# A change to a kernel

A Trainium2 kernel in raw Bass. Each change is traced through the code before it is run; then its result is given, and at the end why.

## The inputs

From the reference program:

~~~python
kernel_name = 'mk_gnn_preln_d2_gnn_r32_42bebf'
_drawn_inputs = setup_inputs
def setup_inputs(seed: int=0):
    np.random.seed(seed)
    _w = jnp.asarray
    def _rec_inputs():
        import jax
        import jax.numpy as jnp
        _gk = jax.random.key(seed)
        x = -0.0002117 + 1 * jax.random.normal(jax.random.fold_in(_gk, 1), (3125, 256), jnp.float32)
        src = jax.random.randint(jax.random.fold_in(_gk, 2), (50000,), 0, 3125, jnp.int32)
        dst = jax.random.randint(jax.random.fold_in(_gk, 3), (50000,), 0, 3125, jnp.int32)
        _o = jnp.argsort(dst, stable=True)
        src = src[_o]
        dst = dst[_o]
        edge_type_8 = jax.random.randint(jax.random.fold_in(_gk, 13), (50000,), 0, 8, jnp.int32)
        return (x, src, dst, edge_type_8)
    x, src, dst, edge_type_8 = _rec_inputs()
    def _L0_gnn_setup():
        import jax, jax.numpy as jnp
        import numpy as np
        N = 3125
        E = 50000
        IN = 256
        OUT = 64
        H = 4
        SLOPE = 0.01
        key = jax.random.key(seed)
        k1, k2, k3, k4, k5 = jax.random.split(key, 5)
        h = jax.random.normal(k1, (N, IN), dtype=jnp.float32)
        W = jax.random.normal(k2, (H, OUT, IN), dtype=jnp.float32) * (1.0 / np.sqrt(IN))
        attn = jax.random.normal(k3, (H, 2 * OUT), dtype=jnp.float32) * (1.0 / np.sqrt(2 * OUT))
        edge_src = jax.random.randint(k4, (E,), 0, N, dtype=jnp.int32)
        edge_dst = jax.random.randint(k5, (E,), 0, N, dtype=jnp.int32)
        return {'h': h, 'W': W, 'attn': attn, 'edge_src': edge_src, 'edge_dst': edge_dst}
    _L0_gnn_all = _L0_gnn_setup()
    _L0_gnn_in = {k: v for k, v in _L0_gnn_all.items() if k in ('W', 'attn')}
    del _L0_gnn_all
    def _L1_gnn_setup():
        import jax, jax.numpy as jnp
        import numpy as np
        N_NODES = 50000
        N_EDGES = 25000
        D_IN = 256
        D_OUT = 256
        N_REL = 8
        key = jax.random.key(seed)
        k_x, k_ei, k_et, k_w = jax.random.split(key, 4)
        x = jax.random.normal(k_x, (N_NODES, D_IN), dtype=jnp.float32)
        edge_index = jax.random.randint(k_ei, (2, N_EDGES), 0, N_NODES, dtype=jnp.int32)
        edge_type = jax.random.randint(k_et, (N_EDGES,), 0, N_REL, dtype=jnp.int32)
        limit = float(np.sqrt(6.0 / (D_IN + D_OUT)))
        weight = jax.random.uniform(k_w, (N_REL, D_IN, D_OUT), dtype=jnp.float32, minval=-limit, maxval=limit)
        bias = jnp.zeros((D_OUT,), dtype=jnp.float32)
        return {'x': x, 'edge_index': edge_index, 'edge_type': edge_type, 'weight': weight, 'bias': bias}
    _L1_gnn_all = _L1_gnn_setup()
    _L1_gnn_in = {k: v for k, v in _L1_gnn_all.items() if k in ('weight', 'bias')}
    del _L1_gnn_all
    return {'x': x, 'src': src, 'dst': dst, 'edge_type_8': edge_type_8, 'L0_gnn_W': _L0_gnn_in['W'], 'L0_gnn_attn': _L0_gnn_in['attn'], 'L1_gnn_weight': _L1_gnn_in['weight'], 'L1_gnn_bias': _L1_gnn_in['bias']}
def setup_inputs(seed=0):
    import zlib
    import numpy as np
    out = dict(_drawn_inputs(seed))
    spreads = {'L1_gnn_bias': (0.0, 0.331)}
    factors = {}
    for name, (base, spread) in spreads.items():
        noise = np.random.default_rng([zlib.crc32(name.encode()), seed]).standard_normal(out[name].shape)
        drawn = base * np.exp(spread * noise) if base else spread * noise
        out[name] = jnp.asarray(drawn.astype(out[name].dtype))
    for name, factor in factors.items():
        out[name] = (out[name] * factor).astype(out[name].dtype)
    return out
~~~

## The kernel

This version passes the check below. Parts that the changes do not touch are left out, as marked.

~~~python
import concourse.bass as bass
from concourse import mybir
from contextlib import ExitStack
P = 128
N, E, D = 3125, 50000, 256
H, DH, R = 4, 64, 8
NB = -(-N // P)
NBP = NB + 1
EP, EC = 125, 400
CH, NCH = 100, 4
T = 17
NT = 416
TL = NT - (NB - 1) * T
TG = NT // NCH
ZW = D + 2 * H
ZC = D + 3 * H
MW = D + H
ZR = 4
K = 8
NBATCH = NT // K
RB = 4
# ... lines 22 to 29 stand in the diff
XB = (2, 3)
AB = 4
EPS = 1e-5
SLOPE = 0.01
NO_NODE = -200.0
# ... lines 35 to 45 stand in the diff
class Chain:
    def __init__(self, eng, sem):
        self.eng, self.sem, self.n, self.off = eng, sem, 0, 0
    def __call__(self, ins):
        ins.then_inc(self.sem, 1)
        self.n += 1
        self.eng.wait_ge(self.sem, self.off + self.n)
# ... lines 53 to 59 left out
def build(nc, x, src, dst, etype, w0, attn, w1, bias, out):
    f32, f16, bf16, i32, u16 = (mybir.dt.float32, mybir.dt.float16, mybir.dt.bfloat16, mybir.dt.int32,
                                mybir.dt.uint16)
    ALU, ACT, AX = mybir.AluOpType, mybir.ActivationFunctionType, mybir.AxisListType
    ds = bass.ds
    with ExitStack() as ctx:
        def sb(name, shape, dt=f32):
            return ctx.enter_context(nc.sbuf_tensor(name, shape, dt))
        def sem(name):
            return ctx.enter_context(nc.semaphore(name))
# ... lines 70 to 76 left out
        iota16 = sb("iota16", [P, NT], f16)
        pidx = sb("pidx", [P, 1])
# ... lines 79 to 87 stand in the diff
        before_p = sb("before_p", [P, P], f16)
        upto_p = sb("upto_p", [P, P], f16)
        before_t = sb("before_t", [P, NCH, EC], f16)
        part_b = sb("part_b", [32 + NB, NB], f16)
        pidx_32 = sb("pidx_32", [P, 1])
# ... lines 93 to 104 stand in the diff
        sall = sb("sall", [P, NB, 3 * H])
        mv = sb("mv", [P, NB, 2])
# ... lines 107 to 131 left out
        Hs = sb("Hs", [EP, S, NT + 2], f16)
        Ls = sb("Ls", [EP, S, 2, P], f16)
        Hs_i = Hs[:, :, :].rearrange("p k t -> p (k t)").bitcast(i32)
        e_nxt = Ls[:, :, :, :].rearrange("p k g n -> p (k g n)").bitcast(i32)[:, 0:EC]
        ti = sb("ti", [P, NB * T], i32)
        tj = sb("tj", [P, NT], i32)
        iota_i = tj
        pos = sb("pos", [EP, EC])
        hi16 = sb("hi16", [EP, EC], f16)
        hn16 = sb("hn16", [EP, EC], f16)
        drops = sb("drops", [EP, 1])
# ... lines 143 to 154 stand in the diff
        tiles_i = sb("tiles_i", [NB, 1], i32)
        tiles_f = sb("tiles_f", [NB, 1], f16)
        incl = sb("incl", [NB, 1])
        passed = sb("passed", [NB, NT], f16)
        base = sb("base", [32 + NB, EC], f16)
        base_i = Hs_i[0:NB, 0:EC]
        hi_d = Hs_i[0:EP, 0:EC]
        first_e = sb("first_e", [TG, NCH])
        first_i = sb("first_i", [TG, NCH], i32)
        tile_b = sb("tile_b", [TG, NCH])
# ... lines 165 to 171 stand in the diff
        idx1 = sb("idx1", [P, NT], i32)
        lof1 = sb("lof1", [P, NT + 2 * K])
        bt = [sb(f"bt{w}", [P, NT], i32) for w in range(2)]
        rows = sb("rows", [P, 2, T * P], f16)
# ... lines 176 to 181 left out
        bank = [ctx.enter_context(nc.psum_tensor(f"bank{i}", [P, 512], f32)) for i in range(8)]
        iota_ps = bank[5][:, 0:P]
        weights = bank[1][:, T * 6 * H:T * 7 * H].rearrange("p (k h) -> p k h", h=H)
        s_xlast, s_xpad, s_dst, s_edges, s_w0, s_attn, s_azero, s_w1, s_bias = (
            sem(n) for n in ("x_last_in", "x_pad", "targets_in", "edges_in", "w0_in", "attn_in", "attn_zeroed", "w1_in", "bias_in"))
        s_x = [sem(f"x_in{c}") for c in range(XC)]
        s_iota, s_const = sem("iota_made"), sem("consts_made")
        dve_own = sem("dve_own")
        def per_sort(name):
            return [sem(f"{name}{w}") for w in range(2)]
        s_oh, s_cnt, s_cntc, s_tot, s_tiles, s_incl, s_passed, s_bt, s_btc = (
            per_sort(n) for n in ("onehots_made", "counts_summed", "counts_copied", "totals_summed", "tiles_made",
                                  "incl_summed", "passed_made", "bt_summed", "bt_copied"))
# ... lines 195 to 201 stand in the diff
        s_first, s_firstc, s_slices, s_tl, s_tt = (
            sem(n) for n in ("first_summed", "first_made", "slices_in", "slices_local", "slices_turned"))
        s_keyrow, s_keyout = sem("key_rows_made"), sem("key_rows_stored")
        s_idx0 = sem("tiles_ready")
        s_sorting = sem("places_made")
        slow_own = sem("dve_own_in_general")
        s_wt, s_wtc, s_attnc = sem("w0_turned"), sem("w0_turned_copied"), sem("attn_spread")
        s_ident, s_placed, s_oh_again, s_cnt_again = (
            sem(n) for n in ("ident_made", "all_ranks_taken", "source_onehots_again", "source_counts_again"))
        s_var, s_std, s_ln = sem("var_ready"), sem("std_ready"), sem("ln_ready")
        s_h, s_hT, s_hTc, s_z, s_zc, s_zs = (
            sem(n) for n in ("h_ready", "h_turned", "h_turned_copied", "z_summed", "z_copied", "z_scores_copied"))
        s_zout = [sem(f"z_stored{r}") for r in range(ZR)]
        s_top, s_topa, s_sdm, s_acc0z = sem("top_ready"), sem("top_all_ready"), sem("sdm_ready"), sem("acc_zeroed")
        s_row = [sem(f"lof_rows_in{r}") for r in range(2)]
        s_row_first = [sem(f"first_lof_rows_in{r}") for r in range(2)]
        s_g = [sem(f"gathered{r}") for r in range(2)]
        s_OT, s_sd, s_ev, s_ex, s_msg, s_O, s_agg, s_fin0 = (
            sem(n) for n in ("onehot_turned", "scores_summed", "logits_ready", "weights_ready", "msg_ready", "onehot",
                             "agg_summed", "bucket_final"))
        s_var1, s_std1, s_ln1 = sem("var1_ready"), sem("std1_ready"), sem("ln1_ready")
        s_h1, s_hT1, s_hT1c = sem("h1_ready"), sem("h1_turned"), sem("h1_turned_copied")
        s_xt, s_xtc = sem("xt_summed"), sem("xt_copied")
        s_xtout = [sem(f"xt_stored{u}") for u in range(2)]
        s_g1 = [sem(f"gathered1_{j}") for j in range(RB * K // 4)]
        s_O1, s_agg1, s_acc1 = sem("onehot1"), sem("agg1_summed"), sem("agg1_taken")
        s_turn = sem("gather_turn")
        s_mfree, s_midx, s_min, s_mdiag, s_mspread = (
            sem(n) for n in ("max_free", "max_idx_copied", "max_rows_in", "max_onehots", "max_rows_spread"))
        s_gfree, s_gidx, s_gin, s_gO, s_gT, s_gTc, s_gsd, s_gev, s_gex, s_gmsg, s_gagg = (
            sem(n) for n in ("gen_free", "gen_idx_copied", "gen_rows_in", "gen_onehot", "gen_turned", "gen_turned_copied",
# ... lines 233 to 238 stand in the diff
            with eng.Fori(0, NB // 2) as i:
                for step in steps:
# ... lines 241 to 255 left out
        def _(sp):
            def columns(a):
                return a.rearrange("(p t) -> p t", t=EC)
            sp.dma_start(e_dst[:, :], columns(dst)).then_inc(s_dst, 16)
            for c in range(XC):
                at = slice(c * (NB - 1) // XC, (c + 1) * (NB - 1) // XC)
# ... lines 262 to 265 left out
            for a, (pad, arr) in enumerate(((key_pad, dst), (row_pad, src))):
                sp.dma_start(columns(pad[0:E]), columns(arr)).then_inc(s_key, 16)
                sp.dma_start(pad[E:E + P].rearrange("(a p) -> a p", a=1), pads[:, a, :]).then_inc(s_key, 16)
            for tile, arr in ((e_src, src), (e_typ, etype)):
                sp.dma_start(tile[:, :], columns(arr)).then_inc(s_edges, 16)
            sp.wait_ge(s_key, 64)
            sp.dma_start(e_nxt[:, :], columns(key_pad[1:E + 1])).then_inc(s_keyn, 16)
            sp.dma_start(bias_b[:, :], bias.rearrange("(a d) -> a d", a=1).to_broadcast((P, D))).then_inc(s_bias, 16)
            for b in range(NB):
                sp.wait_ge(s_zc, b + 1)
                sp.dma_start(z_table[b * P:(b + 1) * P, :], zst[:, b % ZR, 0:ZW]).then_inc(s_zout[b % ZR], 16)
            xt_v = xt_table.rearrange("(n r) d -> n (r d)", r=R)
            def store_xt(b):
                sp.wait_ge(s_xtc, 4 * b + 4)
                sp.dma_start(xt_v[b * P:(b + 1) * P, :], stage[:, b % 2, :]).then_inc(s_xtout[b % 2], 16)
            for b in range(2, NB):
# ... lines 282 to 288 stand in the diff
                    store_xt(b - 4)
            for b in range(NB - 4, NB):
                store_xt(b)
            out_v = out[0:full, :].rearrange("(b p) d -> p b d", p=P)
            for c in range(NB // FC):
                sp.wait_ge(s_fin, c + 1)
                n = min(FC, NB - 1 - c * FC)
                sp.dma_start(out_v[:, c * FC:c * FC + n, :], xs[:, c * FC:c * FC + n, :]).then_inc(s_out, 16)
            sp.dma_start(out[full:N, :], xs[0:rest, NB - 1, :]).then_inc(s_out, 16)
            sp.wait_ge(s_out, 16 * (NB // FC + 1))
        @block.gpsimd
        def _(pool):
            pool.iota(iota_i[:, :], pattern=[[1, NT]], base=0, channel_multiplier=0).then_inc(s_iota, 1)
# ... lines 302 to 321 left out
            with pool.If(pool.value_load(odd_it[0:1, 0:1], min_val=0, max_val=1) > 0):
                pool.wait_ge(s_cnt[1], 1)
                pool.memset(acc[:, :, :], 0.0).then_inc(s_acc0z, 1)
                for free, copied, landed_in in ((s_mfree, s_midx, s_min), (s_gfree, s_gidx, s_gin)):
                    with pool.Fori(0, NT) as t:
                        pool.wait_ge(free, t + 1)
                        pool.sem_inc(s_turn, 1)
                        pool.tensor_copy(idx_now[:, 0:1], idx1[:, ds(t, 1)]).then_inc(copied, 1)
                        pool.wait_ge(copied, t + 1)
                        pool.sem_inc(s_turn, 1)
# ... lines 332 to 335 left out
                    pool.sem_inc(s_turn, 1)
            pool.wait_ge(s_idx0, 1)
            for b in range(NB):
                if b >= 2:
                    pool.wait_ge(s_agg, b - 1)
                for k in range(tiles_in(b)):
                    q = b * T + k
                    pool.indirect_dma_start(
# ... lines 344 to 353 stand in the diff
                    G[:, t % (RB * K), 0:D], None, xt_table,
                    bass.IndirectOffsetOnAxis(ap=idx1[:, t:t + 1], axis=0),
                ).then_inc(s_g1[t % (RB * K) // 4], 16)
        @block.vector
        def _(dve):
# ... lines 359 to 367 left out
            def variance(at):
# ... lines 369 to 376 left out
                V.scalar_tensor_tensor(var[:, at], half[:, at], 0.25, var[:, at], ALU.mult, ALU.add).then_inc(s_var, 1)
            def scale_and_shift(at, call):
                dve.wait_ge(s_std, call)
                own(V.reciprocal(rstd[:, at], rstd[:, at]))
                V.scalar_tensor_tensor(nmr[:, at], mean[:, at], -1.0, rstd[:, at], ALU.mult, ALU.mult).then_inc(s_ln, 1)
            a, b_ = ti[0:EP, 0:EC], tj[0:EP, 0:EC]
            def digits(w, link):
                key = e_dst if w == 0 else e_src
                if w == 0:
                    link(V.tensor_copy(a, e_src[:, :]))
                else:
# ... lines 388 to 398 stand in the diff
                link(V.tensor_copy(hi16[:, :], tmp))
                for b in range(NB):
                    last = V.tensor_scalar(onehot_of[w][0:EP, b, :], hi16[:, :], float(b), None, ALU.is_equal)
                    if b % OH == OH - 1:
                        last.then_inc(made, 1)
            def copy_counts(summed, copied):
                dve.wait_ge(summed, 1)
# ... lines 406 to 416 left out
            def split_base(w, link):
# ... lines 418 to 421 left out
                V.tensor_tensor(base[32:32 + NB, :], bank[7][0:NB, 0:EC], base_i[:, :], ALU.subtract).then_inc(s_based[w], 1)
# ... lines 423 to 425 left out
            def ranks(w, b0, b1):
                for b in range(b0, b1):
                    dve.wait_ge(s_rank[w], b + 1)
                    if b:
                        dve.wait_ge(s_rankc[w], b)
                    V.copy_predicated(pos[:, :], onehot_of[w][0:EP, b, :].bitcast(u16),
                                      bank[RANK_BANKS[b % 3]][0:EP, 0:EC]).then_inc(s_rankc[w], 1)
            def places(w, link):
# ... lines 434 to 461 stand in the diff
            V.tensor_copy(iota[:, :], iota_i[:, 0:P])
            V.tensor_copy(tile_bucket, ti[0:NB, 0:NT])
# ... lines 464 to 466 left out
            V.sem_inc(s_ident, 1)
# ... lines 468 to 494 left out
            variance(slice(LN_CUT, NBP))
            V.memset(ones_f[:, :], 1.0)
            V.memset(zeros16[:, :], 0.0)
# ... lines 498 to 504 stand in the diff
            for c in range(NCH):
                own(V.tensor_scalar(pidx_c[:, c:c + 1], pidx[:, :], float(c * CH), None, ALU.add))
            dve.wait_ge(s_keyn, 16)
            own(V.tensor_scalar(b_, e_nxt[:, :], 7, None, ALU.logical_shift_right))
            own(V.tensor_copy(hn16[:, :], b_))
            own(V.tensor_tensor(pos[:, :], hn16[:, :], hi16[:, :], ALU.is_lt))
            V.tensor_reduce(drops[:, :], pos[:, :], AX.X, ALU.add).then_inc(s_drop, 1)
# ... lines 512 to 534 left out
            def onehots(numbers, lof, t0, into, n):
                return V.tensor_tensor(into, numbers.rearrange("p (a n) -> p a n", a=1).to_broadcast((P, n, P)),
                                       lof[:, ds(t0, n)].rearrange("p (k a) -> p k a", a=1).to_broadcast((P, n, P)),
                                       ALU.is_equal)
            def bucket_onehot(b):
                if b >= 2:
                    dve.wait_ge(s_agg, b - 1)
                n, at = tiles_in(b), b % 2 * T
# ... lines 543 to 574 left out
            with dve.If(dve.value_load(odd_it[0:1, 0:1], min_val=0, max_val=1) > 0):
                slow = Chain(dve, slow_own)
# ... lines 577 to 583 left out
                ranks(0, 0, NB)
                places(0, slow)
                V.sem_inc(s_sorting, 1)
# ... lines 587 to 593 stand in the diff
                with dve.Fori(0, NT) as t:
                    slow.enter(t, 4)
                    b = V.value_load(bt[0][0:1, ds(t, 1)], min_val=0, max_val=NB - 1)
                    V.tensor_scalar(O[:, 0, :], iota[:, :], lof1[:, ds(t, 1)], None, ALU.is_equal)
# ... lines 598 to 607 left out
                    V.sem_inc(s_mfree, 1)
# ... lines 609 to 648 left out
            own(V.tensor_tensor(sd3[:, :, 2, :], sd_left[:, :, :], sd3[:, :, 1, :], ALU.subtract))
            V.sem_inc(s_sdm, 1)
            own(V.tensor_copy(iota_ps, iota[:, :]))
# ... lines 652 to 658 stand in the diff
                sums = bank[1][:, 0:n * 6 * H].rearrange("p (k s c) -> p k s c", s=3, c=2 * H)
                dve.wait_ge(s_sd, b + 1)
                dve.wait_ge(s_g[b % 2], landed(b))
                own(V.tensor_tensor(lg[:, 0:n, :], g[:, :, D:ZW], sums[:, :, 0, :], ALU.add))
# ... lines 663 to 674 left out
            def columns(c0, c1):
                for c in range(c0, c1):
                    place_onehot(1, c, c % S, c - S + 1 if c >= S else None)
            def finish_bucket(b):
# ... lines 679 to 682 left out
                for h in range(H):
                    at = slice(h * DH, (h + 1) * DH)
                    last = V.scalar_tensor_tensor(xs[:, b, at], num[:, at], rden[:, h:h + 1], xs[:, b, at], ALU.mult, ALU.add)
                own(last)
                V.sem_inc(s_fin0, 1)
                own(V.bn_stats(stats[:, b, :], xs[:, b, :]))
                V.bn_aggr(mv[:, b, :], stats[:, b, :]).then_inc(s_var1, 1)
            def second_norm(b):
                dve.wait_ge(s_std1, b + 1)
                own(V.reciprocal(rstd[:, b:b + 1], rstd[:, b:b + 1]))
                V.scalar_tensor_tensor(nmr[:, b:b + 1], mv[:, b, 0:1], -1.0, rstd[:, b:b + 1], ALU.mult, ALU.mult).then_inc(s_ln1, 1)
# ... lines 694 to 717 stand in the diff
            def load_buckets(name, t0):
# ... lines 719 to 737 stand in the diff
                q = xs[:, ds(c * FC, FC), :]
                V.scalar_tensor_tensor(q, r, 0.0, q, ALU.max, ALU.add).then_inc(s_fin, 1)
        @block.scalar
        def _(act):
            A = nc.scalar
            def deviation(at, call):
                act.wait_ge(s_var, call)
                A.activation(rstd[:, at], var[:, at], ACT.Sqrt, bias=epst[:, 0:1]).then_inc(s_std, 1)
# ... lines 746 to 752 stand in the diff
                    act.dma_start(attn_sd[a * DH:(a + 1) * DH, s:s + 1],
                                  attn[0:1, s * DH:(s + 1) * DH].rearrange("a d -> d a")).then_inc(s_attn, 16)
            act.wait_ge(s_azero, 1)
            A.activation(rstd[:, 0:1], epst[:, 0:1], ACT.Sqrt)
            act.wait_ge(s_attn, 64)
            for j in range(2):
                for a in range(2):
                    at = slice(a * DH, (a + 1) * DH)
# ... lines 761 to 807 left out
            def weigh(b):
                n, at = tiles_in(b), b % 2 * T
                act.wait_ge(s_ev, b + 1)
                A.activation(weights[:, 0:n, :], ev[:, 0:n, :], ACT.Exp).then_inc(s_ex, 1)
                A.activation(G[:, at:at + n, D:MW], ev[:, 0:n, :], ACT.Exp).then_inc(s_ex, 1)
# ... lines 813 to 815 left out
            def deviation1(b):
                act.wait_ge(s_var1, b + 1)
                A.activation(rstd[:, b:b + 1], mv[:, b, 1:2], ACT.Sqrt, bias=epst[:, 0:1]).then_inc(s_std1, 1)
            def next_h(b):
                act.wait_ge(s_ln1, b + 1)
                if b >= 2:
                    act.wait_ge(s_hT1, b - 1)
                A.activation(hn[:, b % 2, :], xs[:, b, :], ACT.Relu, bias=nmr[:, b:b + 1], scale=rstd[:, b:b + 1]).then_inc(s_h1, 1)
            def copy_hT1(b):
                act.wait_ge(s_hT1, b + 1)
                if b >= 2:
                    act.wait_ge(s_xt, 4 * (b - 1))
                A.copy(hT[:, b % 2, :, :].rearrange("p j n -> p (j n)"), bank[4][:, 0:D]).then_inc(s_hT1c, 1)
            def copy_xt(b, c0, c1):
                if b >= 2 and c0 == 0:
                    act.wait_ge(s_xtout[b % 2], 16 * (b // 2))
                for c in range(c0, c1):
# ... lines 833 to 847 stand in the diff
                copy_hT1(b - 1)
                steps(c0 + 10, c1)
            b = NB - 1
            copy_xt(b - 1, 0, 2)
# ... lines 852 to 857 left out
            n = 2 * R
            bias_row = bias_b[:, :].rearrange("p (a d) -> p a d", a=1)
            A.copy(acc1[:, 0:n, :], bias_row.to_broadcast((P, n, D))).then_inc(s_acc1z, 1)
# ... lines 861 to 866 stand in the diff
            T_.sem_inc(s_hotu[0], S)
            def edges_of_buckets(w, made, summed):
                for b in range(NB):
                    if b % OH == 0:
                        pe.wait_ge(made, b // OH + 1)
# ... lines 872 to 874 left out
                last.then_inc(summed, 1)
            def totals(copied, summed):
# ... lines 877 to 879 left out
                last.then_inc(summed, 1)
# ... lines 881 to 906 left out
            def tiles_of_buckets(w):
                totals(s_cntc[w], s_tot[w])
                pe.wait_ge(s_tiles[w], 1)
                T_.matmul(bank[6][0:NB, 0:1], upto_p[0:NB, 0:NB], tiles_f[:, :], start=True, stop=True).then_inc(s_incl[w], 1)
# ... lines 911 to 915 left out
                T_.matmul(bank[6][:, 0:NT], ones16[0:NB, :], passed[:, :], start=True, stop=True).then_inc(s_bt[w], 1)
            def rank(w, b):
                if b >= 3:
                    pe.wait_ge(s_rankc[w], b - 2)
                o = bank[RANK_BANKS[b % 3]][0:EP, 0:EC]
# ... lines 921 to 939 stand in the diff
                last = T_.matmul(bank[7][0:TG, 8 + 2 * c:10 + 2 * c], later[:, c * TG:(c + 1) * TG], cntw[:, :], start=True, stop=True)
            last.then_inc(s_first, 1)
            pe.wait_ge(s_wtc, 1)
            turn_h(0)
            for b in range(NB):
# ... lines 945 to 947 left out
                if b == TURN_AT:
# ... lines 949 to 956 left out
                    T_.matmul(bank[7][:, 20:21], ones_f[0:NB, :], over[:, :], start=False, stop=True).then_inc(s_odds, 1)
            edges_of_buckets(1, s_oh[1], s_cnt[1])
            pe.wait_ge(s_odd, 1)
            with pe.If(pe.value_load(odd_it[0:1, 0:1], min_val=0, max_val=1) > 0):
# ... lines 961 to 964 left out
                for b in range(NB):
                    rank(0, b)
                pe.wait_ge(s_rankc[0], NB)
                open_sums(4)
# ... lines 969 to 975 stand in the diff
                    T_.matmul(bank[3][:, :], ones_f[:, :], O[:, 1:1 + H, :].rearrange("p h e -> p (h e)"),
                              start=True, stop=True).then_inc(s_mspread, 1)
                with pe.Fori(0, NT) as t:
                    pe.wait_ge(s_gO, t + 1)
                    T_.transpose(bank[2][:, 0:P], O[:, 0, :], ident[:, :]).then_inc(s_gT, 1)
                    pe.wait_ge(s_gTc, t + 1)
                    T_.matmul(bank[3][:, 0:2 * H], O[:, 1, :], sd_now[:, :], start=True, stop=True).then_inc(s_gsd, 1)
                    pe.wait_ge(s_gmsg, t + 1)
                    T_.matmul(bank[4][:, 0:MW], O[:, 0, :], G[:, 0, 0:MW], start=True, stop=True).then_inc(s_gagg, 1)
                edges_of_buckets(1, s_oh_again, s_cnt_again)
            tiles_of_buckets(1)
# ... lines 987 to 993 stand in the diff
                if b >= 1:
                    pe.wait_ge(s_ev, b)
# ... lines 996 to 999 left out
            def aggregate(b):
                n, at = tiles_in(b), b % 2 * T
# ... lines 1002 to 1004 left out
                    pe.wait_ge(s_fin0, b)
                for m, ks in enumerate(pieces(n)):
# ... lines 1007 to 1014 stand in the diff
                if b >= 1:
                    pe.wait_ge(s_hT1c, b)
# ... lines 1017 to 1019 left out
            def layer1_table(b):
                pe.wait_ge(s_hT1c, b + 1)
                for c in range(4):
                    if b * 4 + c >= 2:
                        pe.wait_ge(s_xtc, b * 4 + c - 1)
                    for q in range(2):
                        for j in range(2):
# ... lines 1027 to 1068 stand in the diff
    import numpy as _np
    import concourse.bacc as _bacc
    from concourse import mybir as _mybir
# ... lines 1072 to 1084 left out
~~~

## The check

Each version is built for the chip and then run in the instruction-level simulator with its race detector on. The run must end, and the outputs must be finite and agree with the reference within bounds. A version can fail by a data race, a semaphore race, a deadlock, NaN or inf, wrong values, a read of memory that it has not written, or a refusal by the build. The simulator fills memory that was never written with NaN and refuses most reads of bytes that still belong to an earlier tile. The race detector takes semaphore waits and drains, with what follows from them, as order. Queue order serves between TensorE's matmuls and transposes, except in the row-tile case below; on another engine it does not order a compute instruction's write after an earlier compute instruction's read, whatever the distance. It also counts as data races, when nothing orders them, two engines on one PSUM bank and 32-partition quadrant, reads included; two matmuls from different row tiles of one tiling mode into one bank and quadrant; and two Pool instructions in which different Q7 cores both read or both write the same 16 partitions, the cores being counted from each operand's start partition. A wait on an engine's compute instruction covers its earlier compute instructions. Most reads of SBUF or PSUM bytes last written under another tensor's name are refused, padding included.

## Change 1, to the kernel above

~~~diff
--- before.py
+++ after.py
@@ -22,8 +22,12 @@
 XC = 4
 FC = 5
 S = 10
+S2 = 8
+NA = 224
+LATE = 192
+LAG = 4
 RANK_BANKS = (4, 2, 3)
-RANKS_AHEAD = 13
+RANK_CUTS = (13, 19, NB)
 OH = 5
 TURN_AT = 15
 LN_CUT = 12
@@ -35,11 +39,11 @@
 NO_SCORE = -1e30
 MAX_SPREAD = 16.0
 assert EP * EC == E and CH * NCH == EC and E // P + NB <= NT < E // P + NB + 2 * K and NB % FC == 0 and NB % 2 == 1
-assert 0 < TL < T and EC % S == 0 and NB % OH == 0 and NBATCH % RB == 0 and RB * K <= 2 * T
+assert 0 < TL < T and EC % S == 0 and NB % OH == 0 and LATE % (RB * K) == 0 and LATE + 2 * K <= NA and S2 == K and NBATCH % RB == 0 and RB * K <= 2 * T
 def tiles_in(b):
     return T if b < NB - 1 else TL
 def columns_of(b):
-    return (0, 0) if b == 0 else ((b - 1) * EC // (NB - 1), b * EC // (NB - 1))
+    return (0, 0) if b < 2 else ((b - 2) * EC // (NB - 2), (b - 1) * EC // (NB - 2))
 def pieces(n):
     cuts = [0, (n + 2) // 3, (2 * n + 2) // 3, n]
     return [slice(a, b) for a, b in zip(cuts, cuts[1:])]
@@ -79,9 +83,9 @@
         pidx_c = sb("pidx_c", [P, NCH])
         ident = sb("ident", [P, P])
         ones16 = sb("ones16", [P, P], f16)
-        zeros16 = sb("zeros16", [P, NT + 1], f16)
+        zeros16 = sb("zeros16", [P, NT + 2], f16)
         ones_f = sb("ones_f", [P, P])
-        step16 = sb("step16", [P, NT + 1], f16)
+        step16 = sb("step16", [P, NT + 2], f16)
         tile_e = sb("tile_e", [TG, NCH])
         tile_e_i = sb("tile_e_i", [TG, NCH], i32)
         pads = sb("pads", [1, 2, P], i32)
@@ -93,12 +97,12 @@
         before_b = sb("before_b", [P, P], f16)
         G = sb("G", [P, 2 * T, ZW])
         G_flat = G[:, :, :].rearrange("p k z -> p (k z)")
-        U = sb("U", [P, 4 * R * D])
+        U = sb("U", [P, 2 * R * D + NB * EC // 2])
         w1s = U[:, 0:2 * R * D].rearrange("p (j r o) -> p j r o", j=2, r=R)
         stage = U[:, 2 * R * D:4 * R * D].rearrange("p (s n) -> p s n", s=2)
         acc = U[:, 0:NB * MW].rearrange("p (b m) -> p b m", m=MW)
         acc1 = U[:, 0:NB * D].rearrange("p (b d) -> p b d", d=D)
-        zst = U[:, 3 * R * D:3 * R * D + ZR * ZC].rearrange("p (s z) -> p s z", z=ZC)
+        zst = U[:, 0:ZR * ZC].rearrange("p (s z) -> p s z", z=ZC)
         xs = sb("xs", [P, NBP, D])
         hn = sb("hn", [P, 2, D])
         hT = sb("hT", [P, 2, 2, P])
@@ -143,12 +147,12 @@
         over = sb("over", [NB, 1])
         most = sb("most", [NB, 1])
         cntw = sb("cntw", [NB, 2])
-        plo = [G_flat[0:EP, 0:EC], sb("plo1", [EP, EC])]
-        nphi = [G_flat[0:EP, EC:2 * EC], sb("nphi1", [EP, EC])]
-        dig = [G_flat[0:EP, 2 * EC:4 * EC].rearrange("p (g t) -> p g t", g=2), sb("dig1", [EP, 2, EC])]
+        plo = [G_flat[0:EP, 0:EC], sb("plo1", [EP, EC + LAG])]
+        nphi = [G_flat[0:EP, EC:2 * EC], sb("nphi1", [EP, EC + LAG])]
+        dig = [G_flat[0:EP, 2 * EC:4 * EC].rearrange("p (g t) -> p g t", g=2), sb("dig1", [EP, 2, EC + LAG])]
         scratch = sb("scratch", [P, NB * EC // 2])
         onehot_d = scratch[:, :].bitcast(f16).rearrange("p (b t) -> p b t", t=EC)
-        onehot_s = U[:, 0:NB * EC // 2].bitcast(f16).rearrange("p (b t) -> p b t", t=EC)
+        onehot_s = U[:, 2 * R * D:2 * R * D + NB * EC // 2].bitcast(f16).rearrange("p (b t) -> p b t", t=EC)
         onehot_of = [onehot_d, onehot_s]
         O = scratch[:, 0:2 * T * P].rearrange("p (k n) -> p k n", n=P)
         cntT = sb("cntT", [P, NCH, NB], f16)
@@ -165,7 +169,7 @@
         keyT, rowT = (Hs_i[0:TG, n * NCH * P:(n + 1) * NCH * P].rearrange("p (c e) -> p c e", c=NCH) for n in range(2))
         keyF = keyT[:, :, :].bitcast(f32)
         rowF = rowT[:, :, :].bitcast(f32)
-        srt = sb("srt", [P, 2, NT + 1])
+        srt = sb("srt", [P, 2, NT + 2])
         tile_bucket, later = srt[0:NB, 1, 0:NT], srt[0:NB, 0, 0:NT]
         idx0 = sb("idx0", [P, NT], i32)
         lof0 = sb("lof0", [P, NT])
@@ -195,7 +199,8 @@
         s_base, s_based = per_sort("base_summed"), per_sort("base_split")
         s_rank, s_rankc, s_L, s_H, s_hotu, s_srt = (
             per_sort(n) for n in ("rank_summed", "rank_taken", "place_onehots", "tile_steps", "columns_sorted", "sort_summed"))
-        s_sorted1 = sem("tiles_sorted")
+        s_sorted1 = [sem(f"tiles_sorted{r}") for r in range(2)]
+        s_srt_late = sem("late_sort_summed")
         s_oht, s_cntt, s_cnttc, s_tott = sem("target_onehots"), sem("target_counts"), sem("target_counts_copied"), sem("target_totals")
         s_key, s_keyn, s_padk = sem("keys_padded"), sem("next_keys_in"), sem("pad_made")
         s_drop, s_over, s_odds, s_odd = sem("drops_counted"), sem("overflow_counted"), sem("odd_summed"), sem("odd_flag")
@@ -233,6 +238,8 @@
                              "gen_scores", "gen_logits", "gen_weights", "gen_msg", "gen_summed"))
         s_fin, s_out = sem("rows_final"), sem("out_stored")
         s_acc1z = sem("acc1_from_bias")
+        def steps_of(w, t):
+            return NA + 1 if w == 1 and t >= EC - LATE else NT + 2
         def row(t, b):
             return t[:, ds(b, 1), :].rearrange("p b d -> p (b d)")
         def buckets(eng, *steps):
@@ -282,7 +289,7 @@
                 sp.wait_ge(s_OT, b - 1)
                 load_rows(sp, b, s_row[b % 2])
                 if b == 2:
-                    sp.wait_ge(s_placed, 1)
+                    sp.wait_ge(s_sdm, 1)
                     for j in range(2):
                         sp.dma_start(w1s[:, j, :, :], w1[:, j * P:(j + 1) * P, :].rearrange("r p o -> p r o")).then_inc(s_w1, 16)
                 if b >= 4:
@@ -344,10 +351,12 @@
                         G[:, b % 2 * T + k, :], None, z_table,
                         bass.IndirectOffsetOnAxis(ap=idx0[:, q:q + 1], axis=0),
                     ).then_inc(s_g[b % 2], 16)
-            pool.wait_ge(s_sorted1, 1)
+            pool.wait_ge(s_sorted1[0], 1)
             pool.wait_ge(s_xtout[0], 16 * (NB // 2 + 1))
             pool.wait_ge(s_xtout[1], 16 * (NB // 2))
             for t in range(NT):
+                if t == NA:
+                    pool.wait_ge(s_sorted1[1], 1)
                 if t >= RB * K and t % K == 0:
                     pool.wait_ge(s_agg1, t - (RB - 1) * K)
                 pool.indirect_dma_start(
@@ -388,11 +397,11 @@
                     link(V.tensor_scalar(a, e_dst[:, :], 3, None, ALU.logical_shift_left))
                     link(V.tensor_tensor(a, a, e_typ[:, :], ALU.add))
                 link(V.tensor_scalar(b_, a, 4, None, ALU.logical_shift_right))
-                V.tensor_copy(dig[w][:, 0, :], b_)
+                V.tensor_copy(dig[w][:, 0, 0:EC], b_)
                 link(V.tensor_scalar(a, a, 15, 7, ALU.bitwise_and, ALU.logical_shift_left))
                 link(V.tensor_scalar(b_, key[:, :], P - 1, None, ALU.bitwise_and))
                 link(V.tensor_tensor(a, a, b_, ALU.add))
-                link(V.tensor_scalar(dig[w][:, 1, :], a, 1.0, None, ALU.add))
+                link(V.tensor_scalar(dig[w][:, 1, 0:EC], a, 1.0, None, ALU.add))
             def bucket_onehots(w, tmp, link, made):
                 key = e_dst if w == 0 else e_src
                 link(V.tensor_scalar(tmp, key[:, :], 7, None, ALU.logical_shift_right))
@@ -434,28 +443,34 @@
                 dve.wait_ge(s_rankc[w], NB)
                 link(V.tensor_copy(a, pos[:, :]))
                 link(V.tensor_scalar(b_, a, P - 1, None, ALU.bitwise_and))
-                V.tensor_copy(plo[w][:, :], b_)
+                V.tensor_copy(plo[w][:, 0:EC], b_)
                 link(V.tensor_scalar(a, a, 7, None, ALU.logical_shift_right))
-                link(V.tensor_scalar(nphi[w][:, :], a, -1.0, 0.5, ALU.mult, ALU.add))
+                link(V.tensor_scalar(nphi[w][:, 0:EC], a, -1.0, 0.5, ALU.mult, ALU.add))
             def place_onehot(w, t, slot, free):
                 if free is not None:
                     dve.wait_ge(s_hotu[w], free)
                 for g in range(2):
                     V.tensor_scalar(Ls[:, slot, g, :], iota16[0:EP, 0:P], plo[w][:, ds(t, 1)],
                                     dig[w][:, g, ds(t, 1)], ALU.is_equal, ALU.mult).then_inc(s_L[w], 1)
-            def sorted_tiles(w, banks, link):
-                dve.wait_ge(s_srt[w], 1)
+            def take_sums(banks, at, link):
                 for g in range(2):
-                    link(V.tensor_copy(srt[:, g, :], bank[banks + g][:, 0:NT + 1]))
+                    link(V.tensor_copy(srt[:, g, at], bank[banks + g][:, at]))
+            def add_sums(banks, at, link):
                 for g in range(2):
-                    link(V.tensor_tensor(srt[:, g, 0:NT], srt[:, g, 1:NT + 1], srt[:, g, 0:NT], ALU.subtract))
-                link(V.tensor_scalar(srt[:, 1, 0:NT], srt[:, 1, 0:NT], 0.5, None, ALU.mult))
-                link(V.tensor_scalar(ti[:, 0:NT], srt[:, 1, 0:NT], -1.0, 0.0, ALU.add, ALU.max))
-                link(V.tensor_scalar(srt[:, 1, 0:NT], srt[:, 1, 0:NT], 0.0, NO_NODE, ALU.is_equal, ALU.mult))
-                link(V.tensor_scalar(tj[:, :], ti[:, 0:NT], P - 1, None, ALU.bitwise_and))
-                V.tensor_tensor(lof1[:, 0:NT], srt[:, 1, 0:NT], tj[:, :], ALU.add)
-                link(V.tensor_scalar(ti[:, 0:NT], ti[:, 0:NT], 7, None, ALU.logical_shift_right))
-                link(V.scalar_tensor_tensor(idx1[:, :], srt[:, 0, 0:NT], 8.0, ti[:, 0:NT], ALU.mult, ALU.add))
+                    link(V.tensor_tensor(srt[:, g, at], srt[:, g, at], bank[banks + g][:, at], ALU.add))
+            def sorted_tiles(t0, t1, c0, link):
+                n, at = t1 - t0, slice(c0, c0 + t1 - t0)
+                out_at = slice(t0, t1)
+                for g in range(2):
+                    link(V.tensor_tensor(srt[:, g, at], srt[:, g, c0 + 1:c0 + n + 1], srt[:, g, at], ALU.subtract))
+                link(V.tensor_scalar(srt[:, 1, at], srt[:, 1, at], 0.5, None, ALU.mult))
+                link(V.tensor_scalar(ti[:, 0:n], srt[:, 1, at], -1.0, 0.0, ALU.add, ALU.max))
+                link(V.tensor_scalar(srt[:, 1, at], srt[:, 1, at], 0.0, NO_NODE, ALU.is_equal, ALU.mult))
+                link(V.tensor_scalar(tj[:, 0:n], ti[:, 0:n], P - 1, None, ALU.bitwise_and))
+                V.tensor_tensor(lof1[:, out_at], srt[:, 1, at], tj[:, 0:n], ALU.add)
+                link(V.tensor_scalar(ti[:, 0:n], ti[:, 0:n], 7, None, ALU.logical_shift_right))
+                link(V.scalar_tensor_tensor(idx1[:, out_at], srt[:, 0, at], 8.0, ti[:, 0:n], ALU.mult, ALU.add))
+            EARLY, LATER = (0, NA, 0), (NA, NT, NA + 1)
             dve.wait_ge(s_dst, 16)
             bucket_onehots(0, hi_d, own, s_oht)
             dve.wait_ge(s_iota, 4)
@@ -498,7 +513,12 @@
             V.memset(lof1[:, NT:NT + 2 * K], NO_NODE)
             V.memset(base[:, :], 0.0)
             V.memset(step16[:, 0:1], -1.0)
-            V.tensor_copy(step16[:, 1:NT + 1], iota_i[:, :])
+            V.tensor_copy(step16[:, 1:NA + 1], iota_i[:, 0:NA])
+            V.tensor_copy(step16[:, NA + 1:NT + 2], iota_i[:, NA - 1:NT])
+            for g in range(2):
+                V.memset(dig[1][:, g, EC:EC + LAG], 0.0)
+            V.memset(plo[1][:, EC:EC + LAG], 0.0)
+            V.memset(nphi[1][:, EC:EC + LAG], 0.0)
             V.tensor_copy(iota16[:, :], iota_i[:, :])
             scale_and_shift(slice(LN_CUT, NBP), 2)
             V.tensor_scalar(pidx_32[:, :], pidx[:, :], -32.0, None, ALU.add)
@@ -587,7 +607,10 @@
                 with dve.Fori(0, EC // S) as i:
                     for k in range(S):
                         place_onehot(0, i * S + k, k, i * S + (k + 1))
-                sorted_tiles(0, 4, slow)
+                dve.wait_ge(s_srt[0], 1)
+                take_sums(4, slice(0, NT + 2), slow)
+                sorted_tiles(*EARLY, slow)
+                sorted_tiles(*LATER, slow)
                 slow(V.memset(tmp_m[:, :, :], NO_SCORE))
                 dve.wait_ge(s_acc0z, 1)
                 V.sem_inc(s_mfree, 1)
@@ -652,7 +675,7 @@
             tiles_passed(1, own)
             split_base(1, own)
             bucket_of_tile(1)
-            ranks(1, 0, RANKS_AHEAD)
+            ranks(1, 0, RANK_CUTS[0])
             def logits(b):
                 n, at = tiles_in(b), b % 2 * T
                 g = G[:, at:at + n, :]
@@ -694,24 +717,28 @@
             for b in range(NB):
                 c0, c1 = columns_of(b)
                 logits(b)
-                if b >= 1:
+                if b >= 2:
                     columns(c0, c0 + 4)
                 if b + 1 < NB:
                     bucket_onehot(b + 1)
                 if b + 2 < NB:
                     bucket_turned(b + 2)
                 messages(b)
-                if b == 0:
-                    ranks(1, RANKS_AHEAD, NB)
+                if b >= 1:
+                    second_norm(b - 1)
+                if b < 2:
+                    ranks(1, RANK_CUTS[b], RANK_CUTS[b + 1])
+                else:
+                    columns(c0 + 4, c1)
+                if b == 1:
                     places(1, own)
                     V.sem_inc(s_placed, 1)
-                else:
-                    second_norm(b - 1)
-                    columns(c0 + 4, c1)
                 finish_bucket(b)
             second_norm(NB - 1)
-            sorted_tiles(1, 6, own)
-            V.sem_inc(s_sorted1, 1)
+            dve.wait_ge(s_srt[1], 1)
+            take_sums(6, slice(0, NT + 2), own)
+            sorted_tiles(*EARLY, own)
+            V.sem_inc(s_sorted1[0], 1)
             V.sem_inc(s_acc1, AB)
             for n in range(2):
                 onehots(iota_ps, lof1, n * K, O[:, n * K:(n + 1) * K, :], K).then_inc(s_O1, 1)
@@ -719,19 +746,37 @@
                 regs = [dve.alloc_register(f"bucket_{name}_{k}") for k in range(K)]
                 dve.load(regs, bt[1][0:1, ds(t0, K)])
                 return [dve.snap(r, donate=True, min_val=0, max_val=NB - 1) for r in regs]
+            def late_column(c, slot):
+                dve.wait_ge(s_hotu[1], c + (EC - S2 + 1))
+                for g in range(2):
+                    V.tensor_scalar(Ls[:, slot, g, :], iota16[0:EP, 0:P], plo[1][:, ds(c + (EC - LATE), 1)],
+                                    dig[1][:, g, ds(c + (EC - LATE), 1)], ALU.is_equal, ALU.mult).then_inc(s_L[1], 1)
+            def batch(name, first, i, s, late):
+                t0 = i * RB * K + (first + s * K)
+                at = (s + 2) % RB * K
+                onehots(iota_ps, lof1, t0 + 2 * K, O[:, at:at + K, :], K).then_inc(s_O1, 1)
+                buckets_of = load_buckets(f"{name}{s}", t0)
+                for k in range(K):
+                    b = buckets_of[k]
+                    dve.wait_ge(s_agg1, t0 + (k + 1))
+                    dve.wait_ge(s_acc1, t0 + (k + AB))
+                    r = acc1[:, ds(b, 1), :].rearrange("p b d -> p (b d)")
+                    V.tensor_tensor(r, r, bank[k % AB][:, 0:D], ALU.add).then_inc(s_acc1, 1)
+                    if late:
+                        late_column(t0 + (k + LAG), (k + LAG) % S2)
             dve.wait_ge(s_acc1z, 2)
-            with dve.Fori(0, NBATCH // RB) as i:
+            for c in range(LAG):
+                late_column(c, c)
+            with dve.Fori(0, LATE // (RB * K)) as i:
                 for s in range(RB):
-                    t0 = i * RB * K + s * K
-                    at = (s + 2) % RB * K
-                    onehots(iota_ps, lof1, t0 + 2 * K, O[:, at:at + K, :], K).then_inc(s_O1, 1)
-                    buckets_of = load_buckets(f"dve1{s}", t0)
-                    for k in range(K):
-                        b = buckets_of[k]
-                        dve.wait_ge(s_agg1, t0 + (k + 1))
-                        dve.wait_ge(s_acc1, t0 + (k + AB))
-                        r = acc1[:, ds(b, 1), :].rearrange("p b d -> p (b d)")
-                        V.tensor_tensor(r, r, bank[k % AB][:, 0:D], ALU.add).then_inc(s_acc1, 1)
+                    batch("early", 0, i, s, True)
+            dve.wait_ge(s_srt_late, 1)
+            add_sums(6, slice(NA + 1, NT + 2), own)
+            sorted_tiles(*LATER, own)
+            V.sem_inc(s_sorted1[1], 1)
+            with dve.Fori(0, (NT - LATE) // (RB * K)) as i:
+                for s in range(RB):
+                    batch("late", LATE, i, s, False)
             dve.wait_ge(s_acc1, NT + AB)
             with dve.Fori(0, NB // FC) as c:
                 r = acc1[:, ds(c * FC, FC), :]
@@ -746,7 +791,8 @@
             def tile_step(w, t, slot, free):
                 if free is not None:
                     act.wait_ge(s_hotu[w], free)
-                A.activation(Hs[:, slot, 0:NT + 1], step16[0:EP, :], ACT.Sign, bias=nphi[w][:, ds(t, 1)]).then_inc(s_H[w], 1)
+                n = steps_of(w, t)
+                A.activation(Hs[:, slot, 0:n], step16[0:EP, 0:n], ACT.Sign, bias=nphi[w][:, ds(t, 1)]).then_inc(s_H[w], 1)
             act.dma_start(w_rows[:, :, :], w0.rearrange("(j a) o d -> (a o) j d", a=2)).then_inc(s_w0, 16)
             for a in range(2):
                 for s in range(2):
@@ -833,15 +879,17 @@
                     act.wait_ge(s_xt, b * 4 + c + 1)
                     A.copy(stage[:, b % 2, c * 512:(c + 1) * 512], bank[XB[c % 2]][:, :]).then_inc(s_xtc, 1)
             weigh(0)
+            weigh(1)
+            deviation1(0)
+            next_h(0)
+            copy_hT1(0)
             act.wait_ge(s_placed, 1)
-            for b in range(1, NB):
+            for b in range(2, NB):
                 c0, c1 = columns_of(b)
-                if b >= 2:
-                    copy_xt(b - 2, 0, 2)
+                copy_xt(b - 2, 0, 2)
                 weigh(b)
                 steps(c0, c0 + 4)
-                if b >= 2:
-                    copy_xt(b - 2, 2, 4)
+                copy_xt(b - 2, 2, 4)
                 deviation1(b - 1)
                 steps(c0 + 4, c0 + 10)
                 next_h(b - 1)
@@ -861,6 +909,11 @@
             act.wait_ge(s_xtout[0], 16 * (NB // 2 + 1))
             act.wait_ge(s_xtout[1], 16 * (NB // 2))
             A.copy(acc1[:, n:NB, :], bias_row.to_broadcast((P, NB - n, D))).then_inc(s_acc1z, 1)
+            with act.Fori(0, LATE // S2) as i:
+                for k in range(S2):
+                    act.wait_ge(s_hotu[1], i * S2 + (k + EC - S2 + 1))
+                    A.activation(Hs[:, k, 0:NT - NA + 1], step16[0:EP, NA + 1:NT + 2], ACT.Sign,
+                                 bias=nphi[1][:, ds(i * S2 + (k + EC - LATE), 1)]).then_inc(s_H[1], 1)
         @block.tensor
         def _(pe):
             T_ = nc.tensor
@@ -921,19 +974,26 @@
                 T_.matmul(o, before_p[0:EP, 0:EP], onehot_of[w][0:EP, b, :], start=True, stop=False)
                 T_.matmul(o, part_b[:, b:b + 1].to_broadcast((32 + NB, EP)), base[:, :], start=False,
                           stop=True).then_inc(s_rank[w], 1)
-            def open_sums(banks):
+            def open_sums(banks, at=slice(0, NT + 2)):
                 for g in range(2):
-                    T_.matmul(bank[banks + g][:, 0:NT + 1], zeros16[0:EP, 0:P], zeros16[0:EP, :], start=True, stop=False)
+                    T_.matmul(bank[banks + g][:, at], zeros16[0:EP, 0:P], zeros16[0:EP, at], start=True, stop=False)
             def sort_column(w, banks, t, slot):
                 pe.wait_ge(s_L[w], t * 2 + 2)
                 pe.wait_ge(s_H[w], t + 1)
+                n = steps_of(w, t)
                 for g in range(2):
-                    last = T_.matmul(bank[banks + g][:, 0:NT + 1], Ls[:, slot, g, :], Hs[:, slot, 0:NT + 1], start=False, stop=False)
+                    last = T_.matmul(bank[banks + g][:, 0:n], Ls[:, slot, g, :], Hs[:, slot, 0:n], start=False, stop=False)
                 last.then_inc(s_hotu[w], 1)
-            def close_sums(banks, w):
+            def late_column(c, slot):
+                pe.wait_ge(s_L[1], c * 2 + (2 * EC + 2))
+                pe.wait_ge(s_H[1], c + (EC + 1))
                 for g in range(2):
-                    last = T_.matmul(bank[banks + g][:, 0:NT + 1], zeros16[0:EP, 0:P], zeros16[0:EP, :], start=False, stop=True)
-                last.then_inc(s_srt[w], 1)
+                    last = T_.matmul(bank[6 + g][:, NA + 1:NT + 2], Ls[:, slot, g, :], Hs[:, slot, 0:NT - NA + 1], start=False, stop=False)
+                last.then_inc(s_hotu[1], 1)
+            def close_sums(banks, summed, at=slice(0, NT + 2)):
+                for g in range(2):
+                    last = T_.matmul(bank[banks + g][:, at], zeros16[0:EP, 0:P], zeros16[0:EP, at], start=False, stop=True)
+                last.then_inc(summed, 1)
             totals(s_cnttc, s_tott)
             pe.wait_ge(s_over, 1)
             for c in range(NCH):
@@ -969,7 +1029,7 @@
                 with pe.Fori(0, EC // S) as i:
                     for k in range(S):
                         sort_column(0, 4, i * S + k, k)
-                close_sums(4, 0)
+                close_sums(4, s_srt[0])
                 with pe.Fori(0, NT) as t:
                     pe.wait_ge(s_mdiag, t + 1)
                     T_.transpose(bank[2][:, 0:P], O[:, 0, :], ident[:, :])
@@ -987,7 +1047,7 @@
             pe.wait_ge(s_zc, NB)
             pe.wait_ge(s_idx0, 1)
             pe.wait_ge(s_based[1], 1)
-            for b in range(RANKS_AHEAD):
+            for b in range(RANK_CUTS[0]):
                 rank(1, b)
             def scores(b):
                 pe.wait_ge(s_OT, b + 1)
@@ -1007,8 +1067,8 @@
                     pe.wait_ge(s_msg, 3 * b + m + 1)
                     for k in range(ks.start, ks.stop):
                         last = T_.matmul(bank[0][:, 0:MW], O[:, at + k, :], G[:, at + k, 0:MW], start=(k == 0), stop=(k == n - 1))
-                        if b == 0 and k in ranks_within:
-                            rank(1, RANKS_AHEAD + ranks_within.index(k))
+                        if b < 2 and k in ranks_within:
+                            rank(1, RANK_CUTS[b] + ranks_within.index(k))
                 last.then_inc(s_agg, 1)
             def turn_h1(b):
                 pe.wait_ge(s_h1, b + 1)
@@ -1027,42 +1087,55 @@
                             last = T_.matmul(bank[XB[c % 2]][:, q * D:(q + 1) * D], hT[:, b % 2, j, :], w1s[:, j, 2 * c + q, :],
                                              start=(j == 0), stop=(j == 1))
                     last.then_inc(s_xt, 1)
-            ranks_within = [1, 3, 5] + list(range(8, 8 + NB - RANKS_AHEAD - 3))
+            ranks_within = [1, 3, 5, 10, 12, 14]
             pe.wait_ge(s_sdm, 1)
             scores(0)
             for b in range(NB):
                 c0, c1 = columns_of(b)
-                if b == 1:
+                if b == 2:
                     pe.wait_ge(s_btc[1], 1)
                     open_sums(6)
-                if b >= 1:
+                if b >= 2:
                     for t in range(c0, c0 + 4):
                         sort_column(1, 6, t, t % S)
                 aggregate(b)
                 if b + 1 < NB:
                     scores(b + 1)
+                if b == 1:
+                    pe.wait_ge(s_rankc[1], NB)
                 if b >= 1:
                     turn_h1(b - 1)
+                if b >= 2:
                     for t in range(c0 + 4, c1):
                         sort_column(1, 6, t, t % S)
                 if b == 1:
                     pe.wait_ge(s_w1, 32)
                 if b >= 1:
                     layer1_table(b - 1)
-            close_sums(6, 1)
+            close_sums(6, s_srt[1])
             turn_h1(NB - 1)
             layer1_table(NB - 1)
-            pe.wait_ge(s_sorted1, 1)
+            def batch(first, i, s, late):
+                t0 = i * RB * K + (first + s * K)
+                pe.wait_ge(s_O1, i * RB + (first // K + s + 1))
+                for k in range(K):
+                    if k % 4 == 0:
+                        pe.wait_ge(s_g1[(s * K + k) // 4], i * 64 + (first // (RB * K) * 64 + 64))
+                    pe.wait_ge(s_acc1, t0 + (k + 1))
+                    T_.matmul(bank[k % AB][:, 0:D], O[:, s * K + k, :], G[:, s * K + k, 0:D], start=True, stop=True).then_inc(s_agg1, 1)
+                    if late:
+                        late_column(t0 + k, k)
+            pe.wait_ge(s_sorted1[0], 1)
             pe.wait_ge(s_xtc, 4 * NB)
-            with pe.Fori(0, NBATCH // RB) as i:
+            late = slice(NA + 1, NT + 2)
+            open_sums(6, late)
+            with pe.Fori(0, LATE // (RB * K)) as i:
                 for s in range(RB):
-                    t0 = i * RB * K + s * K
-                    pe.wait_ge(s_O1, i * RB + (s + 1))
-                    for k in range(K):
-                        if k % 4 == 0:
-                            pe.wait_ge(s_g1[(s * K + k) // 4], i * 64 + 64)
-                        pe.wait_ge(s_acc1, t0 + (k + 1))
-                        T_.matmul(bank[k % AB][:, 0:D], O[:, s * K + k, :], G[:, s * K + k, 0:D], start=True, stop=True).then_inc(s_agg1, 1)
+                    batch(0, i, s, True)
+            close_sums(6, s_srt_late, late)
+            with pe.Fori(0, (NT - LATE) // (RB * K)) as i:
+                for s in range(RB):
+                    batch(LATE, i, s, False)
 _INS = ['x', 'src', 'dst', 'edge_type_8', 'L0_gnn_W', 'L0_gnn_attn', 'L1_gnn_weight', 'L1_gnn_bias']
 _OUTS = [((N, D), 'float32')]
 def kernel(**inputs):
~~~

### Trace

1. The hunks, in order.
 - Constants: `S2 = 8`, `NA = 224`, `LATE = 192`, `LAG = 4`, `RANK_CUTS = (13, 19, 25)`. `columns_of` now starts at b = 2.
 - `zeros16`, `step16` and `srt` get 418 columns.
 - `U` grows to 9096 words. `zst` moves to U[0:1072] and `onehot_s` to U[4096:9096].
 - `plo1`, `nphi1` and `dig1` gain 4 columns.
 - `s_sorted1` becomes a pair and `s_srt_late` is new.
 - The w1 load waits on `s_sdm` instead of `s_placed`. Pool waits again at t = 224.
 - DVE: slices, split `sorted_tiles`, ranks in three parts, late columns in the gather loop.
 - ACT: buckets 0 and 1 are peeled and a late loop is added.
 - PE: ranks inside buckets 0 and 1, late columns, banks 6 and 7 opened twice.

2. Space. U adds 904 words, 3616 bytes. The rest adds under 100 bytes. Some allocations are left out, so no total can be formed. PSUM use is 418 fp32 columns, within 512.

3. Does step16 carry the right steps? Column 0 is -1, columns 1..224 hold 0..223, and columns 225..417 take `iota_i[:, 223:416]`, 193 values. EARLY (0, 224, 0) subtracts columns 0..224. LATER (224, 416, 225) subtracts 225..417, which gives 192 tiles and starts from the repeated step 223. The counts agree. `zeros16` is cleared over its new width, and the bytes of `step16` are all written by DVE.

4. Do the ranks fit? `ranks_within` has six entries, all below 17. Bucket 0 emits ranks 13..18 and bucket 1 emits 19..24. DVE runs `ranks(1,13,19)` and `ranks(1,19,25)`. Rank 19 needs `s_rankc` 17, given in bucket 0. Both DVE calls follow that bucket's `messages`, so PE's `s_msg` waits can be met. Rank banks are 4, 2 and 3; PE waits for `s_rankc[1]` = 25 before `turn_h1(0)` uses bank 4 and `layer1_table(0)` uses banks 2 and 3. No bank conflict.

5. Can the peeled buckets deadlock? ACT runs weigh(0), weigh(1), deviation1(0), next_h(0), copy_hT1(0).
 - `s_ev` 2 comes from logits(1), which needs scores(1), issued after aggregate(0).
 - `s_var1` 1 comes from finish_bucket(0). `second_norm(0)` on DVE then feeds `s_ln1`, and the ranks follow it.
 - PE reaches turn_h1(0), then layer1_table(0). Its c = 2 needs `s_xtc` 1, from copy_xt(0, 0, 2) after `s_placed`, which DVE gives before finish_bucket(1).
 - c = 3 needs `s_xtc` 2, from the same call.
 
 At b = 2 columns are (0, 17), and at b = 24 (382, 400). All chains end.

6. Stage and onehots. `stage`, U[4096:8192], now lies on `onehot_s`. Its first write is copy_xt(0), behind `s_placed`, which follows all ranks and their `s_rankc` waits. The late `acc1` initialisation keeps its `s_xtout` waits.

7. Is `zst` free when w1 lands? SP stores `zst` and counts `s_zout`, then for b = 2 waits `s_OT` ≥ 1 and `s_sdm` ≥ 1 and writes U[0:4096], over `zst` at 0:1072. Formerly `s_placed` stood after logits(0), which waits for gathers of z_table, hence for the stores. The Trainium skill's DMA page says two DMAs on one queue are not ordered by it. A completed `s_zout` behind `s_sdm` would give the link. DVE's lines before `s_sdm` (maxima, 609 to 648) and Pool's lines 302 to 321 are left out. Pool must wait for the stores before its gathers, and between its If and `s_idx0` no such wait is printed, so one placed ahead of the If is plausible; whether `s_topa` follows it cannot be told. `s_sdm` does stand after the general branch, so `acc` is free. This stays the riskiest place, neither proven nor closed.

8. Column counts. For w = 1, t ≥ 208 uses n = 225, and earlier t uses 418. ACT, PE and Hs share `steps_of`. Columns 225..417 of banks 6 and 7 therefore hold t < 208 at the first close. `take_sums` copies all 418, the late part staying in srt[225:418], since EARLY writes only srt[0:224].

9. Reopening. PE waits `s_sorted1[0]`, then runs `open_sums(6, late)` with start=True. The PSUM page says `first_mm` clears the bits of the bank, not data; columns 225..417 are overwritten with zeros and then accumulate. DVE has finished its reads. `add_sums` waits `s_srt_late`. Sum of both parts: t < 208 plus t 208..399, all 400.

10. Late slots. Late c uses slot c % 8, last held by column 390 + c for c < 8. DVE and ACT wait `s_hotu[1]` ≥ c + 393, so column 392 + c is done. For c = 8 the wait is 401, late column 0 done. PE waits `s_L` ≥ 2c + 802 and `s_H` ≥ c + 401; the prior totals are 800 and 400, so the thresholds are exact. The last PE column, 191, needs 1184 and 592.

11. The excess columns. DVE makes c up to 195, reading index 403 of width 404, zeroed by memsets. Column 195 waits for 588, and PE reaches 592. No hang, and the result is unused.

12. Loop progress. DVE adds tile t after `s_agg1` t + 1, then builds column t + 4. PE issues tile t, then needs column t, built after DVE's tile t - 4. A lead of four keeps it moving.

13. Split gather. The early loop has 6 trips, tiles 0..191, and the late loop 7 trips, 192..415. `lof1` lookahead reaches 207 in the early loop and 215 in the first late batch, under 224. Pool stops at 224 until `s_sorted1[1]`; tiles 192..223 already have idx1. PE's first late batch needs `s_O1` 25, and 2 + 24 = 26 are made. `s_g1` needs 448 on the seventh round, matching. The last one-hots end at column 431, inside lof1.

14. Legality. `load_buckets` now names 64 registers, early and late, each set short-lived; register allocation is not shown to fail. The ops keep their engines and operand kinds. The iota bank is 5, untouched by the late work.

15. Forecast. Every counted semaphore, slot and bank agrees. The riskiest access is the w1 load over `zst`: its printed guard is `sp.wait_ge(s_sdm, 1)`, with any chain back to `s_zout` in lines left out. If that chain is missing and nothing else orders the two, a data race appears. The printed lines show no definite fault, so passing is favoured moderately.

Verdict before the run: it passes the check (chance of passing: 62 in 100).

### Result

The version passed the check. It also gave the right result on a Trainium2 chip.

## Why change 1 passed

A near version failed with a data race:

~~~text
PsumBankConflict: PSUM bank conflict (core 0): PE WRITE(bank4) and the earlier DVE READ(bank4) both use PSUM bank 4, partitions 0-31, and nothing orders them: the earlier instruction is DVE instruction #252 and engine PE is only synchronized with DVE instructions through #249.
Prior Instruction I-3929 : DVE CopyPredicated wait:S[rank_taken1]>=24 out=[dt.float32@pos_set:[[400, 125], [1, 400]]] in=[dt.uint16@U_set+17792:[[18192, 125], [1, 400]], dt.float32@bank4_set:[[512, 125], [1, 400]]]  update:S[rank_taken1]++1
[cut]
~~~

From that version to this one:

~~~diff
--- before.py
+++ after.py
@@ -1102,4 +1102,6 @@
                 if b + 1 < NB:
                     scores(b + 1)
+                if b == 1:
+                    pe.wait_ge(s_rankc[1], NB)
                 if b >= 1:
                     turn_h1(b - 1)
~~~

The place most easily broken is PSUM bank 4 at the end of bucket 1. `RANK_BANKS = (4, 2, 3)` puts rank 24 in bank 4, and `turn_h1(0)` writes bank 4 next. The old order had `ranks(1, RANKS_AHEAD, NB)` and `places` before `finish_bucket(0)`, so the chain through `s_var1`, `s_std1`, `s_ln1` and `s_h1` reached PE only after every rank was taken.

Now DVE runs `second_norm(b - 1)` before `ranks(1, RANK_CUTS[b], RANK_CUTS[b + 1])` in bucket 1. `s_h1` can reach 1 while ranks 19 to 24 are still being copied. PE's own last rank wait is `pe.wait_ge(s_rankc[w], b - 2)`, 22 for rank 24, which covers only rank 21.

The near message fits exactly. DVE #252 waits `rank_taken1` >= 24, so it is the `copy_predicated` of rank 24, and #249, three earlier, is that of rank 21. Its PE write is likely the transpose of `turn_h1(0)`; the message does not print that instruction.

The added `pe.wait_ge(s_rankc[1], NB)` demands 25, given only by rank 24's copy. It also covers banks 2 and 3 before `layer1_table(0)`. The deciding rule is the PSUM page's: two engines on one bank and quadrant must be ordered, reads included; the message reports that conflict.

The trace in hindsight. The forecast was right. Step 4 decided it: "PE waits for `s_rankc[1]` = 25 before `turn_h1(0)` uses bank 4". It did not show why `s_h1` alone falls short, namely that `second_norm(0)` precedes `ranks(1, 19, 25)`.

The recounts hold: 904 words and 3616 bytes, columns (0, 17) and (382, 400), thresholds 1184 and 592, index 403 of width 404, `s_O1` 25 of 26, `s_g1` 448, last one-hot column 431.

Step 7 rested on left-out lines and a guess about Pool's wait ahead of its If; step 15 ranked that place first. The pass settles for the checker that the w1 load is ordered after the `zst` stores, and that the registers of step 14 and the space of step 2 suffice.

To carry over. When a consumer's signal is moved ahead of other work on the same engine, check every PSUM bank that the signal used to protect implicitly. With three rotating banks, a producer's reuse wait leaves the last three reads uncovered before another use of those banks.
